# A change to a kernel

A Trainium2 kernel in raw Bass for eight cores. Each change is traced through the code before it is run; then its result is given, and at the end why.

## The inputs

From the reference program:

~~~python
kernel_name = 'mk_prb_d1_jaxref_r8_ec6bf3'
_drawn_inputs = setup_inputs
def setup_inputs(seed: int=0):
    np.random.seed(seed)
    _w = jnp.asarray
    def _L0_attn_setup():
        import jax, jax.numpy as jnp
        import numpy as np
        import math
        EMB = 128
        HEADS = 16
        B, S = (2, 256)
        key = jax.random.key(seed)
        k_x, k_wq, k_bq, k_wu, k_bu = jax.random.split(key, 5)
        lim = 1.0 / math.sqrt(EMB)
        x = jax.random.normal(k_x, (B, S, EMB), dtype=jnp.float32)
        wq = jax.random.uniform(k_wq, (EMB, EMB), jnp.float32, -lim, lim)
        bq = jax.random.uniform(k_bq, (EMB,), jnp.float32, -lim, lim)
        wu = jax.random.uniform(k_wu, (EMB, EMB), jnp.float32, -lim, lim)
        bu = jax.random.uniform(k_bu, (EMB,), jnp.float32, -lim, lim)
        return {'x': x, 'wq': wq, 'bq': bq, 'wu': wu, 'bu': bu}
    _L0_attn_in = _L0_attn_setup()
    def _L0_ffn_setup():
        import jax, jax.numpy as jnp
        import numpy as np
        D_IN, D_HID = (128, 512)
        def _ternary(key, shape):
            return jax.random.randint(key, shape, -1, 2).astype(jnp.float32)
        def _tlin(x, w, s):
            return jnp.einsum('bsi,oi->bso', x, w) * s
        key = jax.random.key(seed)
        ks = jax.random.split(key, 12)
        inv = lambda fan: 1.0 / np.sqrt(fan).astype(np.float32)
        return {'x': jax.random.normal(ks[0], (4, 256, D_IN), dtype=jnp.float32), 'w1_w': _ternary(ks[1], (D_HID, D_IN)), 'w1_s': jax.random.uniform(ks[2], (D_HID,), dtype=jnp.float32) * inv(D_IN), 'w2_w': _ternary(ks[3], (D_HID, D_IN)), 'w2_s': jax.random.uniform(ks[4], (D_HID,), dtype=jnp.float32) * inv(D_IN), 'h1_w': _ternary(ks[5], (D_HID, D_HID)), 'h1_s': jax.random.uniform(ks[6], (D_HID,), dtype=jnp.float32) * inv(D_HID), 'h2_w': _ternary(ks[7], (D_HID, D_HID)), 'h2_s': jax.random.uniform(ks[8], (D_HID,), dtype=jnp.float32) * inv(D_HID), 'w3_w': _ternary(ks[9], (D_IN, D_HID)), 'w3_s': jax.random.uniform(ks[10], (D_IN,), dtype=jnp.float32) * inv(D_HID)}
    _L0_ffn_in = _L0_ffn_setup()
    _d = {'L0_attn_x': _L0_attn_in['x'], 'L0_attn_wq': _L0_attn_in['wq'], 'L0_attn_bq': _L0_attn_in['bq'], 'L0_attn_wu': _L0_attn_in['wu'], 'L0_attn_bu': _L0_attn_in['bu'], 'L0_ffn_w1_w': _L0_ffn_in['w1_w'], 'L0_ffn_w1_s': _L0_ffn_in['w1_s'], 'L0_ffn_w2_w': _L0_ffn_in['w2_w'], 'L0_ffn_w2_s': _L0_ffn_in['w2_s'], 'L0_ffn_h1_w': _L0_ffn_in['h1_w'], 'L0_ffn_h1_s': _L0_ffn_in['h1_s'], 'L0_ffn_h2_w': _L0_ffn_in['h2_w'], 'L0_ffn_h2_s': _L0_ffn_in['h2_s'], 'L0_ffn_w3_w': _L0_ffn_in['w3_w'], 'L0_ffn_w3_s': _L0_ffn_in['w3_s']}
    _x0 = _d['L0_attn_x']
    _d['L0_attn_x'] = jax.random.normal(jax.random.fold_in(jax.random.key(seed), 1), (32, 256, 128), dtype=_x0.dtype)
    del _x0
    return _d
def setup_inputs(seed=0):
    import zlib
    import numpy as np
    out = dict(_drawn_inputs(seed))
    spreads = {}
    factors = {}
    for name, (base, spread) in spreads.items():
        noise = np.random.default_rng([zlib.crc32(name.encode()), seed]).standard_normal(out[name].shape)
        drawn = base * np.exp(spread * noise) if base else spread * noise
        out[name] = jnp.asarray(drawn.astype(out[name].dtype))
    for name, factor in factors.items():
        out[name] = (out[name] * factor).astype(out[name].dtype)
    return out
~~~

## The kernel

This version passes the check below. Parts that the changes do not touch are left out, as marked.

~~~python
from contextlib import ExitStack
import numpy as np
import concourse.bass as bass
from concourse import mybir
from concourse.alu_op_type import AluOpType as ALU
F32 = mybir.dt.float32
F32R = mybir.dt.float32r
I32 = mybir.dt.int32
I16 = mybir.dt.int16
ACT = mybir.ActivationFunctionType
AX = mybir.AxisListType
CORES = 8
BATCH, SEQ, EMB, HID = 32, 256, 128, 512
TOKENS = BATCH * SEQ // CORES
P = 128
HEADS = 16
HD = EMB // HEADS
NJ = EMB // HD
POS = SEQ
BLOCK_TOK = SEQ // NJ
EPS = 1e-5
SCORE_SCALE = 1.0 / float(np.sqrt(EMB))
TT = 512
TILES = TOKENS // TT
SUB = TT // P
SUBS = TOKENS // P
KB = HID // P
QUAD = 32
QUADS = P // QUAD
HALVES = QUAD // BLOCK_TOK
PARTS = QUAD // HD
CHUNKS = POS // P
GROUPS = SUBS * HALVES
PAIRS = NJ // CHUNKS
PAIR = CHUNKS * HD
UP = 0
# ... lines 37 to 39 left out
WCOLS = W3 + KB * P
SECTIONS = (UP, H1), (H1, H2), (H2, W3), (W3, WCOLS)
LOADS = (UP, UP + 2 * P), (UP + 2 * P, UP + 4 * P), (UP + 4 * P, H1), (H1, H2), (H2, W3), (W3, WCOLS)
UP_LOAD = 0, 1, 2, 2
SCALES, BIAS_U = 0, 4 * KB + 1
IDENT = BIAS_U + 1
SMALL_A = IDENT + P
WQ = SMALL_A
BIAS_Q = WQ + P
WU = BIAS_Q + P
SMALL = WU + P
LARGEST_EXPONENT = 60.0
E_RING = 3
UNITS = TILES * KB
UP_SLOTS = 3
SCORE_SLOTS = 3
WARM_UPS = 12
RING = 4
STORES = (0, 2), (2, 4), (4, 6), (6, 7), (7, 8)
def fast(nc, io, mem, sem, general):
    bank = mem["bank"]
# ... lines 61 to 64 left out
    q_full, v_flat, probs = mem["q_full"], mem["v_flat"], mem["probs"]
# ... lines 66 to 74 left out
    def keys(s):
        return moved_slots[s % RING][:, 0].rearrange("p (h c n) -> p h c n", h=HALVES, c=CHUNKS)
    def queries(s):
        return moved_slots[s % RING][:, 1].rearrange("p (h n) -> p h n", h=HALVES)
    def up_slot(k):
        return bank[:, 2 * (k % UP_SLOTS):2 * (k % UP_SLOTS) + 2]
    def hidden_bank(n):
        return bank[:, (4 + n) % 6]
    def score_slot(i):
        first = 2 * ((i + 1) % SCORE_SLOTS)
        return bank[:, first:first + 2]
    def sub_bank(s):
        return bank[:, 6 + s % 2]
    def weighted(s, h, c, g):
        return v_aug[:, s, g * HALVES + h].rearrange("p (v b) -> p b v", b=CHUNKS)[:, c]
    def flip_area(s):
        return sub_bank(s)[:, P:2 * P]
    def project_area(s):
        if s >= SUBS - 3:
            return bank[:, s - (SUBS - 3), 0:P]
        return sub_bank(s)[:, 2 * P:3 * P]
    with nc.Block() as block:
        @block.sync
        def _(sp):
            x = io["x"].rearrange("p (u s e) -> u p s e", u=TILES, s=SUB)
            def load_raw(n):
                first, end = LOADS[n]
                sp.dma_start(raw[:, first:end], io["weights"][:, first:end]).then_inc(sem[f"raw_loaded{n}"], 16)
            def move_turned(s):
                sp.wait_ge(sem["turned"], (CHUNKS + 1) * (s + 1))
                if s < 2:
                    sp.wait_ge(sem["up_done"], UNITS)
                elif s < RING:
                    sp.wait_ge(sem["hidden_done"], 2 * UNITS)
                else:
                    sp.wait_ge(sem["scores_done"], 2 * HALVES * (s - RING + 1))
                sp.dma_start(moved_slots[s % RING].bitcast(F32), turned[:, s % 2]).then_inc(sem[f"moved{s % RING}"], 16)
            def move_values(u):
                sp.wait_ge(sem["v_spread"], CHUNKS * (u + 1))
                if u == 0:
                    sp.wait_ge(sem["gated_high_done"], UNITS - 2)
                    sp.wait_ge(sem["gated_low_done"], UNITS - 2)
                    sp.wait_ge(sem["gated_low_pool"], 2)
                for n in range(P // BLOCK_TOK):
                    sp.dma_start(v_aug[:, u * SUB:(u + 1) * SUB, n, 0:PAIR], v_flat[n * BLOCK_TOK:(n + 1) * BLOCK_TOK, u].rearrange("t m s e -> t (m s) e")
                                 ).then_inc(sem[f"v_moved{u}"], 16)
            def store(first, end):
                if end > SUBS - 2:
                    sp.wait_ge(sem["tail_added"], end - (SUBS - 2))
                else:
                    sp.wait_ge(sem["attention_added"], end)
                sp.dma_start(io["out"][:, first * P:end * P], y_sum[:, first * P:end * P]).then_inc(sem["y_stored"], 16)
            sp.dma_start(x_nat[:, 0], x[0]).then_inc(sem["x_loaded0"], 16)
            sp.dma_start(mem["small"][:, 0:SMALL_A], io["small"][:, 0:SMALL_A]).then_inc(sem["small_a_loaded"], 16)
            sp.dma_start(x_nat[:, 1], x[1]).then_inc(sem["x_loaded1"], 16)
            load_raw(0)
            load_raw(1)
            load_raw(2)
            sp.wait_ge(sem["x_loaded0"], 16)
            load_raw(3)
            sp.dma_start(mem["small"][:, SMALL_A:SMALL], io["small"][:, SMALL_A:SMALL]).then_inc(sem["small_b_loaded"], 16)
            sp.dma_start(y_sum[:], io["xT"]).then_inc(sem["xT_loaded"], 16)
            load_raw(4)
            load_raw(5)
            for u in range(TILES):
                move_values(u)
            for s in range(SUBS):
                move_turned(s)
            for first, end in STORES:
                store(first, end)
            general["sync"](sp)
        @block.gpsimd
        def _(pool):
            pool.memset(mem["minus_half"][:], -0.5).then_inc(sem["const_set"], 1)
            pool.wait_ge(sem["const_set"], 1)
            def power(u):
                pool.wait_ge(sem["var_ready"], u + 1)
                nc.gpsimd.tensor_tensor(mem["rstd"][:, u], mem["var_eps"][:, u], mem["minus_half"][:], ALU.pow).then_inc(sem["rstd_ready"], 1)
            def round_up_weights(b):
                pool.wait_ge(sem[f"raw_loaded{UP_LOAD[b]}"], 16)
                at = UP + 2 * b * P
                nc.gpsimd.tensor_copy(w_hi[:, at:at + 2 * P], raw[:, at:at + 2 * P]).then_inc(sem["up_rounded"], 1)
            def round_weights(n):
                first, end = SECTIONS[n]
                pool.wait_ge(sem[f"raw_loaded{n + 2}"], 16)
                for at in range(first, end, HID):
                    if n == 1 and at == first + 3 * HID:
                        gated_high(1)
                        gated_low(1)
                    nc.gpsimd.tensor_copy(w_hi[:, at:at + HID], raw[:, at:at + HID]).then_inc(sem["w_rounded"], 1)
            def square_norms(u):
                pool.wait_ge(sem["q_added"], u + 1)
                q = q_full[:, u].rearrange("p s e -> p (s e)")
                nc.gpsimd.tensor_tensor(q_square[:, u], q, q, ALU.mult).then_inc(sem["squared"], 1)
                heads = q_square[:, u].rearrange("p (n d) -> p n d", d=HD)
                for step, half in enumerate((HD // 2, HD // 4, HD // 8)):
                    pool.wait_ge(sem["squared"], 4 * u + step + 1)
                    to = heads[:, :, 0:half] if half > 1 else mem["norms"][:, u * SUB * NJ:(u + 1) * SUB * NJ].unsqueeze(2)
                    nc.gpsimd.tensor_tensor(to, heads[:, :, 0:half], heads[:, :, half:2 * half], ALU.add).then_inc(sem["squared"], 1)
            def q_low(u):
                pool.wait_ge(sem["q_high_done"], u + 1)
                parts = q_parts[:, u].rearrange("p s j c d -> p (s j) c d")
                nc.gpsimd.tensor_tensor(parts[:, :, 1], q_full[:, u].rearrange("p s (j d) -> p (s j) d", d=HD), parts[:, :, 0].bitcast(F32),
                                        ALU.subtract).then_inc(sem["q_low_done"], 1)
            def gated_high(k):
                pool.wait_ge(sem["gated"], k + 1)
                nc.gpsimd.tensor_copy(up_hi[:, k // KB, k % KB], hf[:, k]).then_inc(sem["gated_high_pool"], 1)
            def gated_low(k):
                pool.wait_ge(sem["gated_high_pool"], k + 1)
                high, low = up_hi[:, k // KB, k % KB], up_lo[:, k // KB, k % KB]
                nc.gpsimd.tensor_tensor(low, hf[:, k], high.bitcast(F32), ALU.subtract).then_inc(sem["gated_low_pool"], 1)
            def set_ones():
                pool.wait_ge(sem["gated_high_done"], UNITS - 2)
                pool.wait_ge(sem["gated_low_done"], UNITS - 2)
                pool.wait_ge(sem["gated_low_pool"], 2)
                pool.memset(v_aug[:, :, :, PAIR:], 1.0).then_inc(sem["ones_set"], 1)
            power(0)
            round_up_weights(0)
            power(1)
            round_up_weights(2)
            round_up_weights(3)
            gated_high(0)
            gated_low(0)
            round_weights(1)
            round_weights(2)
            q_low(0)
            square_norms(0)
            q_low(1)
            square_norms(1)
            round_weights(3)
            set_ones()
            general["gpsimd"](pool)
        @block.vector
        def _(dve):
            dve.memset(mid_lo[:, 0, 0].bitcast(F32), 0.0).then_inc(sem["zeros_set"], 1)
            dve.memset(mem["ones_row"][:], 1.0).then_inc(sem["ones_ready"], 1)
            def statistics(u):
                dve.wait_ge(sem[f"x_loaded{u}"], 16)
                for s in range(SUB):
                    nc.vector.bn_stats(out=mem["stats"][:, u, s], in_=x_nat[:, u, s]).then_inc(sem["stats_done"], 1)
            def variance(u):
                dve.wait_ge(sem["stats_done"], SUB * (u + 1))
                for s in range(SUB):
                    nc.vector.bn_aggr(out=mem["moments"][:, u, s], in_=mem["stats"][:, u, s]).then_inc(sem["moments_done"], 1)
                dve.wait_ge(sem["moments_done"], SUB * (u + 1))
                nc.vector.tensor_scalar(mem["var_eps"][:, u], mem["moments"][:, u, :, 1], EPS, None, ALU.add).then_inc(sem["var_ready"], 1)
            def centre(s):
                dve.wait_ge(sem["moments_done"], s + 1)
                nc.vector.tensor_scalar(xn_nat[:, 0, s], x_nat[:, 0, s], mem["moments"][:, 0, s, 0:1], None, ALU.subtract).then_inc(sem["centred"], 1)
            def scale(s):
                dve.wait_ge(sem["rstd_ready"], 1)
                dve.wait_ge(sem["centred"], s + 1)
                nc.vector.tensor_scalar(xn_nat[:, 0, s], xn_nat[:, 0, s], mem["rstd"][:, 0, s:s + 1], None, ALU.mult).then_inc(sem["scaled"], 1)
            def normalise(u):
                dve.wait_ge(sem["moments_done"], SUB * (u + 1))
                dve.wait_ge(sem["rstd_ready"], u + 1)
                for s in range(SUB):
                    nc.vector.tensor_scalar(xn_nat[:, u, s], x_nat[:, u, s], mem["moments"][:, u, s, 0:1], mem["rstd"][:, u, s:s + 1],
                                            ALU.subtract, ALU.mult).then_inc(sem["normed"], 1)
            def xn_low(u):
                dve.wait_ge(sem["transposed"], u + 1)
                dve.wait_ge(sem["xn_hi_done"], u + 1)
                nc.vector.tensor_tensor(xn_lo[:, u], sub_bank(u), xn_hi[:, u].bitcast(F32), ALU.subtract).then_inc(sem["xn_lo_done"], 1)
            def add_bias_q(u):
                dve.wait_ge(sem["q_product"], u + 1)
                nc.vector.tensor_tensor(q_full[:, u], sub_bank(u).rearrange("p (s e) -> p s e", s=SUB),
                                        mem["bias_q"].unsqueeze(1).broadcast_to([P, SUB, P]), ALU.add).then_inc(sem["q_added"], 1)
            def gate(k):
                u, b = divmod(k, KB)
                dve.wait_ge(sem["silu_done"], k + 1)
                nc.vector.scalar_tensor_tensor(out=hf[:, k], in0=up_slot(k)[:, 1], scalar=scales[:, KB + b:KB + b + 1],
                                               in1=silu_out[:, k % UP_SLOTS], op0=ALU.mult, op1=ALU.mult).then_inc(sem["gated"], 1)
            def gated_low(k):
                dve.wait_ge(sem["gated_high_done"], k - 1)
                high, low = up_hi[:, k // KB, k % KB], up_lo[:, k // KB, k % KB]
                nc.vector.tensor_tensor(low, hf[:, k], high.bitcast(F32), ALU.subtract).then_inc(sem["gated_low_done"], 1)
# ... lines 251 to 260 left out
            def judge_weights(n):
                first, end = SECTIONS[n]
                dve.wait_ge(sem[f"raw_loaded{n + 2}"], 16)
                if n == 0:
                    dve.wait_ge(sem["raw_loaded0"], 16)
                    dve.wait_ge(sem["raw_loaded1"], 16)
                low_halves = raw[:, first:end].bitcast(I16).rearrange("p (w two) -> p w two", two=2)[:, :, 0]
                nc.vector.tensor_reduce(out=mem["low_bits"][:, n:n + 1], in_=low_halves, axis=AX.X, op=ALU.max, apply_absolute_value=True
                                        ).then_inc(sem["weights_judged"], 1)
            def worst_low_bits():
                dve.wait_ge(sem["weights_judged"], len(SECTIONS))
                nc.vector.tensor_reduce(out=mem["largest"][:, 1:2], in_=mem["low_bits"][:], axis=AX.X, op=ALU.max).then_inc(sem["worst_ready"], 1)
            def largest_norms():
                dve.wait_ge(sem["squared"], 4 * TILES)
                nc.vector.tensor_reduce(out=mem["largest"][:, 0:1], in_=mem["norms"][:], axis=AX.X, op=ALU.max).then_inc(sem["largest_done"], 1)
            def peak_score():
                dve.wait_ge(sem["largest_flipped"], 1)
                nc.vector.tensor_reduce(out=mem["peak"][:, 0:1], in_=flip_area(0)[0:1], axis=AX.X, op=ALU.max).then_inc(sem["peak_done"], 1)
            def shift():
                dve.wait_ge(sem["peak_spread"], 1)
                nc.vector.tensor_scalar(mem["shift"][:], project_area(0)[:, 0:1], -SCORE_SCALE, None, ALU.mult).then_inc(sem["shift_ready"], 1)
            def raise_flag():
                parts = mem["flag_parts"]
                dve.wait_ge(sem["worst_flipped"], 1)
                dve.wait_ge(sem["peak_done"], 1)
                nc.vector.tensor_reduce(out=mem["peak"][:, 1:2], in_=flip_area(1)[0:1], axis=AX.X, op=ALU.max).then_inc(sem["flag_steps"], 1)
                nc.vector.tensor_scalar(parts[:, 0:1], mem["peak"][:, 0:1], LARGEST_EXPONENT / SCORE_SCALE, None, ALU.is_le).then_inc(sem["flag_steps"], 1)
                dve.wait_ge(sem["flag_steps"], 2)
                nc.vector.scalar_tensor_tensor(out=parts[:, 1:2], in0=mem["peak"][:, 1:2], scalar=0.0, in1=parts[:, 0:1],
                                               op0=ALU.not_equal, op1=ALU.subtract).then_inc(sem["flag_steps"], 1)
                dve.wait_ge(sem["flag_steps"], 3)
                nc.vector.tensor_scalar(mem["flag"][:], parts[:, 1:2], -1.0, None, ALU.not_equal).then_inc(sem["flag_ready"], 1)
            def turn(s):
                src = q_parts[:, s // SUB, s % SUB].bitcast(F32)
                dve.wait_ge(sem["q_low_done"], s // SUB + 1)
                if s < 2:
                    dve.wait_ge(sem["transposed"], TILES)
                else:
                    dve.wait_ge(sem[f"moved{(s - 2) % RING}"], 16 * ((s - 2) // RING + 1))
                for c in range(CHUNKS):
                    nc.vector.transpose(turned[:, s % 2, 0].rearrange("p (h c t m) -> p c m h t", h=HALVES, c=CHUNKS, m=PAIRS)[:, c],
                                        src.rearrange("p (m b) c d -> p b m (c d)", b=CHUNKS)[:, c].unsqueeze(2).broadcast_to([P, PAIRS, 2, 2 * HD])).then_inc(sem["turned"], 1)
                nc.vector.transpose(turned[:, s % 2, 1].rearrange("p (h j t) -> p j h t", h=HALVES, j=NJ),
                                    src.unsqueeze(3).broadcast_to([P, NJ, 2, 2, HD])).then_inc(sem["turned"], 1)
            def turn_outputs(s):
                dve.wait_ge(sem["pv_done"], HALVES * (s + 1))
                nc.vector.transpose(o_tok[:, s % 2], sub_bank(s)).then_inc(sem["o_turned"], 1)
                by_head = o_tok[:, s % 2].rearrange("p (j v) -> p j v", v=QUAD)
                dve.wait_ge(sem["o_turned"], s + 1)
                nc.vector.reciprocal(o_inv[:, s % 2], by_head[:, :, HD]).then_inc(sem["o_inverted"], 1)
                dve.wait_ge(sem["o_inverted"], s + 1)
                if s >= 2:
                    dve.wait_ge(sem["o_flipped"], s - 1)
                nc.vector.tensor_tensor(o_nat[:, s % 2].rearrange("p (j d) -> p j d", d=HD), by_head[:, :, 0:HD],
                                        o_inv[:, s % 2].unsqueeze(2).broadcast_to([P, NJ, HD]), ALU.mult).then_inc(sem["o_normed"], 1)
            def features_out(s):
                dve.wait_ge(sem["o_flipped"], s + 1)
                if s >= 2:
                    dve.wait_ge(sem["projected"], s - 1)
                nc.vector.tensor_copy(o_feat[:, 0, (s % 2) * P:(s % 2 + 1) * P], flip_area(s)).then_inc(sem["o_copied"], 1)
            def add_attention(s):
                dve.wait_ge(sem["projected"], s + 1)
                dve.wait_ge(sem["ff_added"], s // SUB + 1)
                to = y_sum[:, s * P:(s + 1) * P]
                nc.vector.scalar_tensor_tensor(out=to, in0=project_area(s), scalar=mem["bias_u"], in1=to, op0=ALU.add, op1=ALU.add
                                               ).then_inc(sem["attention_added"], 1)
            def add_feed_forward(u):
                dve.wait_ge(sem["down_done"], u + 1)
                dve.wait_ge(sem["xT_loaded"], 16)
                to = y_sum[:, u * TT:(u + 1) * TT]
                nc.vector.scalar_tensor_tensor(out=to, in0=sub_bank(u), scalar=scales[:, 4 * KB:4 * KB + 1], in1=to, op0=ALU.mult, op1=ALU.add
                                               ).then_inc(sem["ff_added"], 1)
# ... lines 333 to 369 left out
                    judge_weights(2)
                    worst_low_bits()
                if n == 11:
                    peak_score()
                if n == 13:
                    shift()
                if n == 14:
                    raise_flag()
                hidden_low(n)
            turn(2)
            add_feed_forward(0)
            turn(3)
            add_feed_forward(1)
            for s in range(SUBS - 2):
                turn_outputs(s)
                if s == SUBS - 3:
                    ahead = dve.mark_branch_hint_location()
                    flag = general["flagged"](dve)
                features_out(s)
                if s + RING < SUBS:
                    turn(s + RING)
                add_attention(s)
            turn_outputs(SUBS - 2)
            turn_outputs(SUBS - 1)
            general["vector"](dve, flag, ahead)
        @block.scalar
        def _(act):
            def load_table(function):
                nc.scalar.activation(mem["table_row"][:], mem["ones_row"][0:1, 0:1], function).then_inc(sem["tables_loaded"], 1)
            def spread_values(u):
                act.wait_ge(sem["q_added"], u + 1)
                for c in range(CHUNKS):
                    nc.scalar.activation(v_flat[:, u].rearrange("p m s (d c) -> p c m s d", c=CHUNKS)[:, c], q_full[:, u].rearrange("p s (m c d) -> p c m s d", m=PAIRS, c=CHUNKS)[:, c],
                                         ACT.Identity).then_inc(sem["v_spread"], 1)
            def scale(s):
                act.wait_ge(sem["rstd_ready"], 1)
                act.wait_ge(sem["centred"], s + 1)
                nc.scalar.activation(xn_nat[:, 0, s], xn_nat[:, 0, s], ACT.Identity, scale=mem["rstd"][:, 0, s:s + 1]).then_inc(sem["scaled_act"], 1)
            def round_up_weights(b):
                act.wait_ge(sem[f"raw_loaded{UP_LOAD[b]}"], 16)
                at = UP + 2 * b * P
                nc.scalar.activation(w_hi[:, at:at + 2 * P], raw[:, at:at + 2 * P], ACT.Identity).then_inc(sem["up_rounded_act"], 1)
            def xn_high(u):
                act.wait_ge(sem["transposed"], u + 1)
                nc.scalar.activation(xn_hi[:, u], sub_bank(u), ACT.Identity).then_inc(sem["xn_hi_done"], 1)
            def xn_whole(u):
                act.wait_ge(sem["xn_lo_done"], u + 1)
                nc.scalar.activation(xn_full[:, u], sub_bank(u), ACT.Identity).then_inc(sem["xn_full_done"], 1)
            def silu(k):
                act.wait_ge(sem["up_done"], k + 1)
                if k >= UP_SLOTS:
                    act.wait_ge(sem["gated"], k - UP_SLOTS + 1)
                nc.scalar.activation(silu_out[:, k % UP_SLOTS], up_slot(k)[:, 0], ACT.Silu, scale=scales[:, k % KB:k % KB + 1]).then_inc(sem["silu_done"], 1)
            def gated_high(k):
                act.wait_ge(sem["gated"], k + 1)
                nc.scalar.activation(up_hi[:, k // KB, k % KB], hf[:, k], ACT.Identity).then_inc(sem["gated_high_done"], 1)
            def q_high(u):
                act.wait_ge(sem["q_added"], u + 1)
                nc.scalar.activation(q_parts[:, u].rearrange("p s j c d -> p (s j) c d")[:, :, 0], q_full[:, u].rearrange("p s (j d) -> p (s j) d", d=HD),
                                     ACT.Identity).then_inc(sem["q_high_done"], 1)
            def gelu(n):
                layer, k = divmod(n, UNITS)
                b = k % KB
                act.wait_ge(sem["hidden_done"], n + 1)
                nc.scalar.activation(hidden_bank(n), hidden_bank(n), ACT.Gelu, scale=scales[:, (2 + layer) * KB + b:(2 + layer) * KB + b + 1]
                                     ).then_inc(sem["gelu_done"], 1)
            def hidden_high(n):
                layer, k = divmod(n, UNITS)
                act.wait_ge(sem["gelu_done"], n + 1)
                if layer == 1:
                    act.wait_ge(sem["hidden_done"], UNITS)
                nc.scalar.activation(hidden_out[layer][0][:, k // KB, k % KB], hidden_bank(n), ACT.Identity).then_inc(sem["high_done"], 1)
            def exponents(n, half):
                act.wait_ge(sem["scores_done"], 2 * n + half + 1)
                if n == 0 and half == 0:
                    act.wait_ge(sem["shift_ready"], 1)
                if n >= E_RING and half == 0:
                    act.wait_ge(sem["pv_done"], n - E_RING + 1)
                nc.scalar.activation(probs[:, n % E_RING, half].rearrange("p g m -> p (g m)"), score_slot(2 * n + half).rearrange("p g n -> p (g n)"),
                                     ACT.Exp, bias=mem["shift"][:, 0:1], scale=SCORE_SCALE).then_inc(sem["exp_done"], 1)
            def last_features(s):
                act.wait_ge(sem["o_flipped"], s + 1)
                act.wait_ge(sem["projected"], s - 1)
                nc.scalar.activation(o_feat[:, 0, (s % 2) * P:(s % 2 + 1) * P], flip_area(s), ACT.Identity).then_inc(sem["tail_copied"], 1)
            def last_sums(s):
                act.wait_ge(sem["projected"], s + 1)
                nc.scalar.activation(y_sum[:, s * P:(s + 1) * P], project_area(s), ACT.Identity, bias=mem["bias_u"]).then_inc(sem["tail_added"], 1)
            def last_blocks():
                for s in (SUBS - 2, SUBS - 1):
                    last_features(s)
                    last_sums(s)
            act.wait_ge(sem["ones_ready"], 1)
            load_table(ACT.Silu)
            for s in range(SUB // 2, SUB):
                scale(s)
            xn_high(0)
            round_up_weights(1)
            for k in range(UNITS):
                silu(k)
                if k == 1:
                    xn_high(1)
                if KB <= k < 2 + KB:
                    gated_high(k - 2)
            act.wait_ge(sem["tables_loaded"], 1)
            load_table(ACT.Gelu)
            for k in range(KB, UNITS):
# ... lines 476 to 478 left out
                gelu(n)
                if n < 2 * UNITS - 1:
                    hidden_high(n)
                if n == 0:
                    xn_whole(1)
                if n == 3:
                    q_high(0)
                if n == 4:
                    q_high(1)
                if n == 5:
                    spread_values(0)
                if n == 6:
                    spread_values(1)
            act.wait_ge(sem["tables_loaded"], 2)
            load_table(ACT.Exp)
            for n in range(GROUPS):
                for half in range(2):
                    exponents(n, half)
            general["scalar"](act, last_blocks)
        @block.tensor
        def _(pe):
            def warm_up(times, to):
                for _ in range(times):
                    nc.tensor.matmul(to, zeros[:, 0:P], zeros, start=True, stop=True)
            def flip_inputs(u):
                for s in range(SUB) if u else (0, 2, 1, 3):
                    if u:
                        pe.wait_ge(sem["normed"], s + 1)
                    elif s < SUB // 2:
                        pe.wait_ge(sem["scaled"], s + 1)
                    else:
                        pe.wait_ge(sem["scaled_act"], s - SUB // 2 + 1)
                    last = nc.tensor.transpose(sub_bank(u)[:, s * P:(s + 1) * P], xn_nat[:, u, s], mem["ident"])
                last.then_inc(sem["transposed"], 1)
            def q_product(u):
                if u == 0:
                    pe.wait_ge(sem["small_b_loaded"], 16)
                pe.wait_ge(sem["xn_full_done"], u + 1)
                pe.wait_ge(sem["xn_hi_done"], u + 1)
                pe.wait_ge(sem["xn_lo_done"], u + 1)
                for s in range(SUB):
                    last = nc.tensor.matmul(sub_bank(u)[:, s * P:(s + 1) * P], xn_full[:, u, s * P:(s + 1) * P], mem["wq"], start=True, stop=True)
                last.then_inc(sem["q_product"], 1)
            def up(k):
                u, b = divmod(k, KB)
# ... lines 524 to 531 left out
                for n, a in enumerate((xn_hi, xn_lo)):
                    if b == 0 and n == 1:
                        pe.wait_ge(sem["xn_lo_done"], u + 1)
                    for half in range(2):
                        at = UP + (2 * b + half) * P
                        last = nc.tensor.matmul(up_slot(k)[:, half], w_hi[:, at:at + P], a[:, u], start=(n == 0), stop=(n == 1))
                last.then_inc(sem["up_done"], 1)
            def hidden(n):
                layer, k = divmod(n, UNITS)
# ... lines 541 to 547 left out
                for i in range(KB):
# ... lines 549 to 557 left out
                    for part, h in enumerate((high, low)):
                        last = nc.tensor.matmul(hidden_bank(n), w_hi[:, at + i * HID:at + i * HID + P], h[:, u, i], start=(i == 0 and part == 0),
                                                stop=(i == KB - 1 and part == 1))
                last.then_inc(sem["hidden_done"], 1)
            def down(u):
                if u == 0:
                    pe.wait_ge(sem["w_rounded"], 2 * KB + 1)
                    pe.wait_ge(sem["shift_ready"], 1)
                else:
                    pe.wait_ge(sem["flag_ready"], 1)
                for i in range(KB):
                    pe.wait_ge(sem["low_done"], UNITS + u * KB + i + 1)
                    for part, h in enumerate((up_hi, up_lo)):
                        last = nc.tensor.matmul(sub_bank(u), w_hi[:, W3 + i * P:W3 + (i + 1) * P], h[:, u, i], start=(i == 0 and part == 0),
                                                stop=(i == KB - 1 and part == 1))
                last.then_inc(sem["down_done"], 1)
            def flip_largest():
                pe.wait_ge(sem["largest_done"], 1)
                pe.wait_ge(sem["q_added"], 1)
                nc.tensor.transpose(flip_area(0)[0:1], mem["largest"][:, 0:1], mem["ident"]).then_inc(sem["largest_flipped"], 1)
            def spread_peak():
                pe.wait_ge(sem["peak_done"], 1)
                pe.wait_ge(sem["ones_ready"], 1)
                nc.tensor.matmul(project_area(0)[:, 0:1], mem["ones_row"][:], mem["peak"][:, 0:1], start=True, stop=True).then_inc(sem["peak_spread"], 1)
            def flip_worst():
                pe.wait_ge(sem["worst_ready"], 1)
                pe.wait_ge(sem["q_added"], 2)
                nc.tensor.transpose(flip_area(1)[0:1], mem["largest"][:, 1:2], mem["ident"]).then_inc(sem["worst_flipped"], 1)
            def scores(n, halves):
                s, h = divmod(n, HALVES)
                if h == 0:
                    pe.wait_ge(sem[f"moved{s % RING}"], 16 * (s // RING + 1))
                last = {}
                for c in range(CHUNKS):
                    for g in range(2 * halves[0], 2 * halves[-1] + 2):
                        rows = slice(g * QUAD, (g + 1) * QUAD)
                        to = score_slot(2 * n + g // 2)[:, g % 2, c * POS:(c + 1) * POS]
                        last = nc.tensor.matmul(to, keys(s)[rows, h, c], queries(s)[rows, h], start=True, stop=True)
                        if c == CHUNKS - 1 and g % 2 == 1:
                            last.then_inc(sem["scores_done"], 1)
            def weighted_values(n):
                s, h = divmod(n, HALVES)
                pe.wait_ge(sem["exp_done"], 2 * n + 2)
                if h == 0:
                    pe.wait_ge(sem[f"v_moved{s // SUB}"], 16 * (P // BLOCK_TOK))
                    if s == 0:
                        pe.wait_ge(sem["ones_set"], 1)
                    if s < 2:
                        pe.wait_ge(sem["ff_added"], s + 1)
                    elif s == SUBS - 1:
                        pe.wait_ge(sem["o_copied"], s - 1)
                    else:
                        pe.wait_ge(sem["attention_added"], s - 1)
                for c in range(CHUNKS):
                    for g in range(QUADS):
                        rows = slice(g * QUAD, (g + 1) * QUAD)
                        out = sub_bank(s)[rows].rearrange("p (j t) -> p j t", j=NJ)[:, :, h * BLOCK_TOK:(h + 1) * BLOCK_TOK]
                        last = nc.tensor.matmul(out, weighted(s, h, c, g), probs[:, n % E_RING, g // 2, g % 2, c * POS:(c + 1) * POS],
                                                start=(c == 0), stop=(c == CHUNKS - 1))
                last.then_inc(sem["pv_done"], 1)
            def flip_outputs(s):
                pe.wait_ge(sem["o_normed"], s + 1)
                nc.tensor.transpose(flip_area(s), o_nat[:, s % 2], mem["ident"]).then_inc(sem["o_flipped"], 1)
            def project(s):
                pe.wait_ge(sem["o_copied"], s + 1)
                if s == SUBS - 3:
                    pe.wait_ge(sem["exp_done"], 2 * GROUPS - 2)
                nc.tensor.matmul(project_area(s), mem["wu"], o_feat[:, 0, (s % 2) * P:(s % 2 + 1) * P], start=True, stop=True).then_inc(sem["projected"], 1)
            def old_sums(s):
                pe.wait_ge(sem["exp_done"], 2 * GROUPS)
                pe.wait_ge(sem["ff_added"], TILES)
                nc.tensor.matmul(project_area(s), mem["ident"], y_sum[:, s * P:(s + 1) * P], start=True, stop=False)
            def project_onto_sums(s):
                pe.wait_ge(sem["tail_copied"], s - (SUBS - 2) + 1)
                nc.tensor.matmul(project_area(s), mem["wu"], o_feat[:, 0, (s % 2) * P:(s % 2 + 1) * P], start=False, stop=True).then_inc(sem["projected"], 1)
            def last_blocks():
                project_onto_sums(SUBS - 2)
                flip_outputs(SUBS - 1)
                project_onto_sums(SUBS - 1)
            pe.wait_ge(sem["zeros_set"], 1)
            warm_up(WARM_UPS, bank[:, 3])
            pe.wait_ge(sem["small_a_loaded"], 16)
            flip_inputs(0)
            warm_up(2, bank[:, 3])
            for k in range(UNITS):
                up(k)
                if k == 1:
                    flip_inputs(1)
            for n in range(2 * UNITS - 1):
                hidden(n)
                if n == 2:
                    q_product(0)
# ... lines 650 to 653 left out
                if n == 12:
                    spread_peak()
                if n == 13:
                    flip_worst()
            pe.wait_ge(sem["low_done"], 12)
            scores(0, (0,))
            hidden(2 * UNITS - 1)
            pe.wait_ge(sem["low_done"], 14)
            scores(0, (1,))
            down(0)
            pe.wait_ge(sem["low_done"], 16)
            scores(1, (0,))
            pe.wait_ge(sem["exp_done"], 1)
            scores(1, (1,))
            down(1)
            for n in range(2, GROUPS):
                s, h = divmod(n, HALVES)
                if n == GROUPS - 2:
                    ahead = pe.mark_branch_hint_location()
                pe.wait_ge(sem["exp_done"], 2 * n - 1)
                scores(n, (0, 1))
                weighted_values(n - 2)
                if h == 0 and s >= 2:
                    flip_outputs(s - 2)
                if h == 1 and 2 <= s < SUBS - 1:
                    project(s - 2)
            project(SUBS - 3)
            weighted_values(GROUPS - 2)
            weighted_values(GROUPS - 1)
            flag = general["flagged"](pe)
            flip_outputs(SUBS - 2)
            old_sums(SUBS - 2)
            old_sums(SUBS - 1)
            general["tensor"](pe, flag, ahead, last_blocks)
def general_programs(nc, io, mem, sem):
    ring, pair, misc = mem["bank"][:, 0:4], mem["bank"][:, 4:6], mem["bank"][:, 6:8]
    xn, scales, y_sum = mem["xn_full"], mem["scales"], mem["y_sum"]
    raw = mem["raw"]
    hidden_a = mem["hf"][:].rearrange("p (u b) t -> p u b t", u=TILES)
    hidden_b = mem["probs"][:, 0:TILES].rearrange("p u i j t -> p u (i j) t")
    gate_out = mem["probs"][:, E_RING - 1, 0, 0]
    heads, values = mem["rows"][:, 0, 0].rearrange("p s e -> p (s e)").rearrange("p (h n) -> p h n", h=HALVES), mem["values"][:]
    row_probs, key_probs = (mem["probs"][:, 0, 0, half].rearrange("p (c k) -> p c k", c=CHUNKS) for half in range(2))
    o_tok, o_inv, o_nat, o_feat = mem["o_tok"][:, 0], mem["o_inv"][:, 0], mem["o_nat"][:, 0], mem["o_feat"][:, 0, 0:P]
    units = [(u, b) for u in range(TILES) for b in range(KB)]
    blocks = [(s, h, g) for s in range(SUBS) for h in range(HALVES) for g in range(QUADS)]
    per_sub = HALVES * QUADS
    hidden_layers = [(layer, u, b) for layer in range(2) for u, b in units]
    def s_(name):
        return sem["general_" + name]
    def flagged(engine):
        engine.wait_ge(sem["flag_ready"], 1)
        return engine.value_load(mem["flag"][0:1, 0:1])
    def sync(sp):
        flag = flagged(sp)
        sp.wait_ge(sem["y_stored"], 16 * len(STORES))
        with sp.If(flag != 0):
            sp.dma_start(y_sum[:], io["xT"]).then_inc(s_("xT_loaded"), 16)
            sp.wait_ge(s_("attention_added"), SUBS)
            sp.dma_start(io["out"], y_sum[:]).then_inc(s_("stored"), 16)
            sp.wait_ge(s_("stored"), 16)
    def gpsimd(pool):
        flag = flagged(pool)
        pool.wait_ge(sem["pv_done"], GROUPS)
        with pool.If(flag != 0):
            pool.memset(values, 1.0).then_inc(s_("ones_set"), 1)
    def tensor(pe, flag, ahead, last_blocks):
        def up(k, u, b):
            if k >= 1:
                pe.wait_ge(s_("gated"), k)
            for half in range(2):
                at = UP + (2 * b + half) * P
                last = nc.tensor.matmul(ring[:, half], raw[:, at:at + P], xn[:, u], start=True, stop=True)
            last.then_inc(s_("up_done"), 1)
        def hidden(n, layer, u, b):
            if n == 0:
                pe.wait_ge(s_("gated"), len(units))
            else:
                pe.wait_ge(s_("gelu_done"), n)
            h, at = ((hidden_a, H1), (hidden_b, H2))[layer]
            for i in range(KB):
                last = nc.tensor.matmul(ring[:, 0], raw[:, at + i * HID + b * P:at + i * HID + (b + 1) * P], h[:, u, i],
                                        start=(i == 0), stop=(i == KB - 1))
            last.then_inc(s_("hidden_done"), 1)
        def down(u):
            pe.wait_ge(s_("gelu_done"), len(hidden_layers))
            for i in range(KB):
                last = nc.tensor.matmul(pair[:, u], raw[:, W3 + i * P:W3 + (i + 1) * P], hidden_a[:, u, i], start=(i == 0), stop=(i == KB - 1))
            last.then_inc(s_("down_done"), 1)
        def one_block(n, s, h, g):
            rows = slice(g * QUAD, g * QUAD + HD)
# ... lines 745 to 748 left out
            for c in range(CHUNKS):
                last = nc.tensor.matmul(ring[:, 2, c * HD:(c + 1) * HD], heads[rows, h, c * P:(c + 1) * P], mem["ident"][rows, rows], start=True, stop=True)
            last.then_inc(s_("v_done"), 1)
            if n >= 1:
                pe.wait_ge(s_("exp_done"), CHUNKS * n)
            for c in range(CHUNKS):
                last = nc.tensor.matmul(ring[:, 0, c * POS:(c + 1) * POS], heads[rows, h, c * P:(c + 1) * P], heads[rows, h], start=True, stop=True)
            last.then_inc(s_("scores_done"), 1)
            pe.wait_ge(s_("exp_done"), CHUNKS * (n + 1))
            if n >= 1:
                pe.wait_ge(s_("probs_out"), n)
            for key in range(CHUNKS):
                for c in range(CHUNKS):
                    at = key * POS + c * P
                    last = nc.tensor.transpose(ring[:, 1, at:at + P], row_probs[:, c, key * P:(key + 1) * P], mem["ident"])
            last.then_inc(s_("flipped"), 1)
            pe.wait_ge(s_("probs_out"), n + 1)
            pe.wait_ge(s_("v_out"), n + 1)
# ... lines 767 to 769 left out
            for key in range(CHUNKS):
                last = nc.tensor.matmul(out, values[:, key], key_probs[:, key], start=(key == 0), stop=(key == CHUNKS - 1))
            last.then_inc(s_("pv_done"), 1)
        def project(s):
            pe.wait_ge(s_("o_normed"), s + 1)
            if s >= 1:
                pe.wait_ge(s_("o_copied"), s)
            nc.tensor.transpose(misc[:, 1, 0:P], o_nat, mem["ident"]).then_inc(s_("o_flipped"), 1)
            pe.wait_ge(s_("o_copied"), s + 1)
            if s >= 1:
                pe.wait_ge(s_("attention_added"), s)
            nc.tensor.matmul(ring[:, 3, 0:P], mem["wu"], o_feat, start=True, stop=True).then_inc(s_("projected"), 1)
        pe.br_eq(flag, 0, on_true="tensor_last", on_false="tensor_general").branch_hint(ahead)
        with nc.body("tensor_general", valid_engines=[pe.engine]):
# ... lines 784 to 799 left out
    def scalar(act, last_blocks):
        flag = flagged(act)
        act.br_eq(flag, 0, on_true="scalar_last", on_false="scalar_general")
        with nc.body("scalar_general", valid_engines=[act.engine]):
            last_blocks()
            for k, (u, b) in enumerate(units):
                act.wait_ge(s_("up_done"), k + 1)
                nc.scalar.activation(gate_out, ring[:, 0], ACT.Silu, scale=scales[:, b:b + 1]).then_inc(s_("silu_done"), 1)
            for n, (layer, u, b) in enumerate(hidden_layers):
                act.wait_ge(s_("hidden_done"), n + 1)
                at = (2 + layer) * KB + b
                nc.scalar.activation((hidden_b, hidden_a)[layer][:, u, b], ring[:, 0], ACT.Gelu, scale=scales[:, at:at + 1]).then_inc(s_("gelu_done"), 1)
            for n in range(len(blocks)):
                act.wait_ge(s_("shift_ready"), n + 1)
# ... lines 814 to 824 left out
        def gate(k, u, b):
            dve.wait_ge(s_("silu_done"), k + 1)
            nc.vector.scalar_tensor_tensor(out=hidden_a[:, u, b], in0=ring[:, 1], scalar=scales[:, KB + b:KB + b + 1], in1=gate_out,
                                           op0=ALU.mult, op1=ALU.mult).then_inc(s_("gated"), 1)
        def add_feed_forward(u):
            dve.wait_ge(s_("down_done"), u + 1)
            dve.wait_ge(s_("xT_loaded"), 16)
            to = y_sum[:, u * TT:(u + 1) * TT]
            nc.vector.scalar_tensor_tensor(out=to, in0=pair[:, u], scalar=scales[:, 4 * KB:4 * KB + 1], in1=to, op0=ALU.mult, op1=ALU.add
                                           ).then_inc(s_("ff_added"), 1)
        def turn_heads(s):
            if s >= 1:
                dve.wait_ge(s_("pv_done"), per_sub * s)
            src = mem["q_full"][:, s // SUB, s % SUB].rearrange("p (j d) -> p j d", d=HD).unsqueeze(2).broadcast_to([P, NJ, PARTS, HD])
            nc.vector.transpose(heads.rearrange("p h (j t) -> p j h t", j=NJ), src).then_inc(s_("heads_turned"), 1)
# ... lines 840 to 863 left out
            nc.vector.tensor_copy(o_feat, misc[:, 1, 0:P]).then_inc(s_("o_copied"), 1)
# ... lines 865 to 869 left out
        dve.br_eq(flag, 0, on_true="vector_end", on_false="vector_general").branch_hint(ahead)
# ... lines 871 to 883 left out
SEMS = ("x_loaded0 x_loaded1 small_a_loaded small_b_loaded raw_loaded0 raw_loaded1 raw_loaded2 raw_loaded3 raw_loaded4 raw_loaded5 xT_loaded y_stored zeros_set tables_loaded const_set "
# ... lines 885 to 889 left out
GENERAL_SEMS = [f"general_{n}" for n in (
    "xT_loaded stored up_done silu_done gated hidden_done gelu_done down_done ff_added heads_turned v_done v_out ones_set scores_done "
    "max_done shift_ready exp_done flipped probs_out pv_done o_turned o_inverted o_normed o_flipped o_copied projected attention_added").split()]
INPUTS = ("x", "xT", "weights", "small")
def build(nc, arrays):
    io = {n: nc.dram_tensor(f"in_{n}", arrays[f"in_{n}"].shape, F32, kind="ExternalInput").ap() for n in INPUTS}
    io["out"] = nc.dram_tensor("out_T", (EMB, TOKENS), F32, kind="ExternalOutput").ap()
    with ExitStack() as keep:
        mem = {}
        def sbuf(stack, name, shape, dtype=F32):
            mem[name] = stack.enter_context(nc.sbuf_tensor(name, shape, dtype))
        def psum(stack, name, shape):
            mem[name] = stack.enter_context(nc.psum_tensor(name, shape, F32))
# ... lines 903 to 907 left out
        for name, first, end in (("scales", SCALES, BIAS_U), ("bias_u", BIAS_U, IDENT), ("ident", IDENT, SMALL_A), ("wq", WQ, BIAS_Q),
                                 ("bias_q", BIAS_Q, WU), ("wu", WU, SMALL)):
            mem[name] = mem["small"][:, first:end]
        sem = {n: keep.enter_context(nc.semaphore(n)) for n in SEMS + GENERAL_SEMS}
# ... lines 912 to 926 left out
def kernel(L0_attn_x, L0_attn_wq, L0_attn_bq, L0_attn_wu, L0_attn_bu, L0_ffn_w1_w, L0_ffn_w1_s, L0_ffn_w2_w, L0_ffn_w2_s,
# ... lines 928 to 930 left out
    def laid(a):
        return np.ascontiguousarray(np.asarray(a))
    def inputs_down(w):
        return np.asarray(w).T.reshape(-1, P, w.shape[0]).transpose(1, 0, 2).reshape(P, -1)
    def columns(v):
        return np.asarray(v).reshape(-1, P).T
# ... lines 937 to 939 left out
    small += [np.eye(P, dtype=np.float32), np.asarray(L0_attn_wq).T, np.tile(np.asarray(L0_attn_bq), (P, 1)), np.asarray(L0_attn_wu).T]
# ... lines 941 to 948 left out
~~~

## The check

Each version is built for the chip and then run in the instruction-level simulator with its race detector on. The run must end, and the outputs must be finite and agree with the reference within bounds. A version can fail by a data race, a semaphore race, a deadlock, NaN or inf, wrong values, a read of memory that it has not written, or a refusal by the build. The simulator fills memory that was never written with NaN and refuses most reads of bytes that still belong to an earlier tile. The race detector takes semaphore waits and drains, with what follows from them, as order. Queue order serves between TensorE's matmuls and transposes, except in the row-tile case below; on another engine it does not order a compute instruction's write after an earlier compute instruction's read, whatever the distance. It also counts as data races, when nothing orders them, two engines on one PSUM bank and 32-partition quadrant, reads included; two matmuls from different row tiles of one tiling mode into one bank and quadrant; and two Pool instructions in which different Q7 cores both read or both write the same 16 partitions, the cores being counted from each operand's start partition. A wait on an engine's compute instruction covers its earlier compute instructions. Most reads of SBUF or PSUM bytes last written under another tensor's name are refused, padding included.

## Change 1, to the kernel above

~~~diff
--- before.py
+++ after.py
@@ -382,14 +382,15 @@
             add_feed_forward(1)
             for s in range(SUBS - 2):
                 turn_outputs(s)
-                if s == SUBS - 3:
-                    ahead = dve.mark_branch_hint_location()
-                    flag = general["flagged"](dve)
                 features_out(s)
                 if s + RING < SUBS:
                     turn(s + RING)
+                if s == SUBS - 3:
+                    turn_outputs(SUBS - 2)
                 add_attention(s)
-            turn_outputs(SUBS - 2)
+            ahead = dve.mark_branch_hint_location()
+            flag = general["flagged"](dve)
+            features_out(SUBS - 2)
             turn_outputs(SUBS - 1)
             general["vector"](dve, flag, ahead)
         @block.scalar
@@ -455,9 +456,9 @@
                 act.wait_ge(sem["projected"], s + 1)
                 nc.scalar.activation(y_sum[:, s * P:(s + 1) * P], project_area(s), ACT.Identity, bias=mem["bias_u"]).then_inc(sem["tail_added"], 1)
             def last_blocks():
-                for s in (SUBS - 2, SUBS - 1):
-                    last_features(s)
-                    last_sums(s)
+                last_sums(SUBS - 2)
+                last_features(SUBS - 1)
+                last_sums(SUBS - 1)
             act.wait_ge(sem["ones_ready"], 1)
             load_table(ACT.Silu)
             for s in range(SUB // 2, SUB):
@@ -615,6 +616,23 @@
                         last = nc.tensor.matmul(out, weighted(s, h, c, g), probs[:, n % E_RING, g // 2, g % 2, c * POS:(c + 1) * POS],
                                                 start=(c == 0), stop=(c == CHUNKS - 1))
                 last.then_inc(sem["pv_done"], 1)
+            def last_scores():
+                for c in range(CHUNKS):
+                    for g in range(QUADS):
+                        rows = slice(g * QUAD, (g + 1) * QUAD)
+                        to = score_slot(2 * GROUPS - 2 + c)[:, g % 2, g // 2 * POS:(g // 2 + 1) * POS]
+                        last = nc.tensor.matmul(to, keys(SUBS - 1)[rows, HALVES - 1, c], queries(SUBS - 1)[rows, HALVES - 1], start=True, stop=True)
+                    last.then_inc(sem["scores_done"], 1)
+            def last_values(c):
+                s, h = SUBS - 1, HALVES - 1
+                pe.wait_ge(sem["exp_done"], 2 * GROUPS - 1 + c)
+                for g in range(QUADS):
+                    rows = slice(g * QUAD, (g + 1) * QUAD)
+                    out = sub_bank(s)[rows].rearrange("p (j t) -> p j t", j=NJ)[:, :, h * BLOCK_TOK:(h + 1) * BLOCK_TOK]
+                    last = nc.tensor.matmul(out, weighted(s, h, c, g), probs[:, (GROUPS - 1) % E_RING, c, g % 2, g // 2 * POS:(g // 2 + 1) * POS],
+                                            start=(c == 0), stop=(c == CHUNKS - 1))
+                if c == CHUNKS - 1:
+                    last.then_inc(sem["pv_done"], 1)
             def flip_outputs(s):
                 pe.wait_ge(sem["o_normed"], s + 1)
                 nc.tensor.transpose(flip_area(s), o_nat[:, s % 2], mem["ident"]).then_inc(sem["o_flipped"], 1)
@@ -624,14 +642,16 @@
                     pe.wait_ge(sem["exp_done"], 2 * GROUPS - 2)
                 nc.tensor.matmul(project_area(s), mem["wu"], o_feat[:, 0, (s % 2) * P:(s % 2 + 1) * P], start=True, stop=True).then_inc(sem["projected"], 1)
             def old_sums(s):
-                pe.wait_ge(sem["exp_done"], 2 * GROUPS)
+                pe.wait_ge(sem["exp_done"], 2 * GROUPS - 2 if s == SUBS - 2 else 2 * GROUPS - 1)
                 pe.wait_ge(sem["ff_added"], TILES)
                 nc.tensor.matmul(project_area(s), mem["ident"], y_sum[:, s * P:(s + 1) * P], start=True, stop=False)
             def project_onto_sums(s):
-                pe.wait_ge(sem["tail_copied"], s - (SUBS - 2) + 1)
+                if s == SUBS - 1:
+                    pe.wait_ge(sem["tail_copied"], 1)
+                else:
+                    pe.wait_ge(sem["o_copied"], s + 1)
                 nc.tensor.matmul(project_area(s), mem["wu"], o_feat[:, 0, (s % 2) * P:(s % 2 + 1) * P], start=False, stop=True).then_inc(sem["projected"], 1)
             def last_blocks():
-                project_onto_sums(SUBS - 2)
                 flip_outputs(SUBS - 1)
                 project_onto_sums(SUBS - 1)
             pe.wait_ge(sem["zeros_set"], 1)
@@ -666,7 +686,7 @@
             pe.wait_ge(sem["exp_done"], 1)
             scores(1, (1,))
             down(1)
-            for n in range(2, GROUPS):
+            for n in range(2, GROUPS - 1):
                 s, h = divmod(n, HALVES)
                 if n == GROUPS - 2:
                     ahead = pe.mark_branch_hint_location()
@@ -677,12 +697,17 @@
                     flip_outputs(s - 2)
                 if h == 1 and 2 <= s < SUBS - 1:
                     project(s - 2)
+            weighted_values(GROUPS - 3)
+            pe.wait_ge(sem["exp_done"], 2 * GROUPS - 3)
+            last_scores()
             project(SUBS - 3)
             weighted_values(GROUPS - 2)
-            weighted_values(GROUPS - 1)
+            flip_outputs(SUBS - 2)
+            last_values(0)
+            old_sums(SUBS - 2)
             flag = general["flagged"](pe)
-            flip_outputs(SUBS - 2)
-            old_sums(SUBS - 2)
+            last_values(1)
+            project_onto_sums(SUBS - 2)
             old_sums(SUBS - 1)
             general["tensor"](pe, flag, ahead, last_blocks)
 def general_programs(nc, io, mem, sem):
~~~

### Trace

1. Hunks, in order.
 - Vector loop: the flag load moves after the loop; `turn_outputs(6)` comes before `add_attention(5)`; `features_out(6)` is new on this engine. Touches o_tok, o_nat, o_feat, bank 6, `o_copied`.
 - Scalar `last_blocks`: `last_features(6)` is dropped, so `tail_copied` reaches 1 only.
 - Tensor: new `last_scores` (banks 2 to 5, `scores_done`) and `last_values` (bank 7, `pv_done`).
 - `old_sums` and `project_onto_sums`: other wait values; `project_onto_sums(6)` leaves `last_blocks`.
 - Tensor loop ends at n=14; the tail is reordered.

2. Constants: SUBS=8, HALVES=2, GROUPS=16, CHUNKS=2, QUADS=4, QUAD=32, POS=256, SCORE_SLOTS=3, E_RING=3. `score_slot(i)` starts at bank `2 * ((i + 1) % 3)`. So i=27 has banks 2,3; i=28 banks 4,5; i=29 banks 0,1; i=30 banks 2,3; i=31 banks 4,5.

3. Does `last_scores` overwrite scores still being read? It follows `pe.wait_ge(sem["exp_done"], 2 * GROUPS - 3)`, which is 29. The exponents of i=27 are count 28 and those of i=28 are count 29. Both slots are free, so this is closed by that wait.

4. Which banks do the row tiles of `last_scores` write? The operands are `keys(SUBS - 1)[rows, HALVES - 1, c]` with rows = 32g to 32g+31, so K=32 and the row tile is g. Each output covers 128 partitions, all four quadrants. The destination is `score_slot(2 * GROUPS - 2 + c)[:, g % 2, g // 2 * POS:...]`. For c=0:
 - g=0: bank 2, columns 0 to 255
 - g=1: bank 3, columns 0 to 255
 - g=2: bank 2, columns 256 to 511
 - g=3: bank 3, columns 256 to 511
For c=1 the same happens in banks 4 and 5. Row tiles 0 and 2 share bank 2, and row tiles 1 and 3 share bank 3.

5. Did the earlier `scores` share banks likewise? Its destination is `score_slot(2 * n + g // 2)[:, g % 2, c * POS:(c + 1) * POS]`. For n=14, i=28: g=0 has bank 4, g=1 bank 5; i=29: g=2 has bank 0, g=3 bank 1. The two values of c return to the same bank with the same g. Each row tile had its own bank within a group, so the new layout truly changes this property.

6. Does anything order g=0 and g=2 of `last_scores`? Between them in the queue stands only the g=1 matmul. The function has no wait inside, and its only increment follows g=3. The Trainium skill, in its PSUM page, says that different row tiles cannot access one PSUM bank at the same time, that software must synchronise them, and that two such writes of one tiling mode into one bank and quadrant raise a collision at 4 or more fp32 columns per matmul. Queue order therefore does not serve here. The tiling mode is the same for all four (32 rows, 128 columns). This is a data race on every schedule in which `last_scores` runs, and it runs unconditionally before the branch.

7. Is the content of the new layout right? `exponents(15, half)` turns slot 30+half into `probs[:, 0, half]`, element for element. `last_values(c)` reads `probs[:, 15 % 3, c, g % 2, g // 2 * POS:...]`, which matches chunk c, row group g. It waits for `exp_done` 31 and then 32. The values are consistent.

8. Do the start flags of `last_values` survive? c=0 starts in bank 7, quadrant g; c=1 accumulates there. Between them stand `old_sums(6)` in bank 1 and nothing in bank 7, since `flip_outputs(6)` (bank 6) comes earlier. The h=0 columns lose only bits, not data. These matmuls have K=128 and separate output quadrants, so no row tiles meet.

9. Counts of `pv_done`: the loop n=2..14 gives weighted values 0 to 12, then 13, 14, and `last_values(1)` the sixteenth. `turn_outputs(6)` waits for 14, `turn_outputs(7)` for 16. `exponents(15, 0)` waits for 13, which frees ring slot 0 after group 12. Nothing is missing.

10. Can the tail deadlock? Vector: `features_out(5)` needs `o_flipped` 6, issued by `flip_outputs(5)` at n=14. `turn_outputs(6)` needs `pv_done` 14 and `o_flipped` 5. `add_attention(5)` needs `projected` 6, from `project(5)`, whose `o_copied` 6 comes earlier. `features_out(6)` needs `o_flipped` 7 and `projected` 5; `project_onto_sums(6)` needs `o_copied` 7. Each increment precedes its waiter without a cycle in the printed lines. Flag readiness belongs to `down(1)`'s earlier wait.

11. Reuse in the vector reorder: `turn_outputs(6)` rewrites o_tok half 0, last read by the product of block 4. `features_out(5)` waits for `o_flipped` 6, which needs `o_normed` 6 on the vector engine, covering that earlier product. `features_out(6)` rewrites the o_feat half read by `project(4)`, closed by `projected` 5. Bank 6 has no tensor work between the sixth flip and its copy.

12. Tail banks: `old_sums(6)` takes bank 1, slot i=29, released at `exp_done` 30. `old_sums(7)` takes bank 2, slot i=30, released at 31. The exponents left then read only banks 4,5, so these are separate. `last_features(7)` waits for `projected` 6, the last reader of the o_feat half it writes, and its single `tail_copied` meets the wait for 1.

13. Left out: parts of the general programs and of the vector and tensor bodies. They do not stand between the matmuls of `last_scores`, which is printed whole.

14. Weighing: the waits, counts and data layout of the reordered tail hold. The one fault found is certain: row tiles 0 and 2 write bank 2 (1 and 3 write bank 3, and likewise banks 4 and 5) in the same quadrants with nothing ordering them. The run is expected to be stopped by the race detector at `last_scores`.

Verdict before the run: it fails with a data race (chance of passing: 4 in 100).

### Result

The version failed with a data race.

~~~text
PsumBankConflict: PSUM bank conflict (core 0): PE WRITE(bank) and the earlier PE WRITE(bank) both use PSUM bank 2, partitions 0-31, and nothing orders them: the earlier instruction is PE instruction #453 and engine PE is only synchronized with PE instructions through #433. PSUM collision: two Tensor Engine matmuls from different row tiles (stationary operands at SBUF partitions 0 and 64, tiling mode 32x128) write the same PSUM bank quadrant (partitions 0-127 and 0-127) without ordering. The PE array runs different row tiles of one tiling mode concurrently; on trn2 this is NRT error 1004 (PSUM_COLLISION) at 4 or more fp32 columns per matmul and silently wrong sums at 1-2 columns.
Prior Instruction I-2332 :  PE Matmult wait:S[exp_done]>=29 out=[dt.float32@bank_set+1024:[[4096, 128], [1, 256]]] in=[dt.float32r@mid_hi_set+2816:[[4096, 32], [1, 256]], dt.float32r@mid_hi_set+768:[[4096, 32], [1, 128]]] start_tensor_calc=True stop_tensor_calc=True tile_size=(32, 128) tile_position=(0, 0) 
Current Instruction I-2334 :  PE Matmult out=[dt.float32@bank_set+1280:[[4096, 128], [1, 256]]] in=[dt.float32r@mid_hi_set+264960:[[4096, 32], [1, 256]], dt.float32r@mid_hi_set+262912:[[4096, 32], [1, 128]]] start_tensor_calc=True stop_tensor_calc=True tile_size=(32, 128) tile_position=(64, 0) 
~~~

## Trying a fix

Steps 4 and 6 found it: in bank 2, PE #453 (partition 0, g=0) precedes the current matmul (partition 64, g=2) with no ordering. Each row tile needs its own bank. Dividing halves by row group instead of chunk supplies this in all four banks and keeps the values split.

~~~diff
--- before.py
+++ after.py
@@ -618,19 +618,21 @@
                 last.then_inc(sem["pv_done"], 1)
             def last_scores():
+                for half in range(2):
+                    for c in range(CHUNKS):
+                        for g in (2 * half, 2 * half + 1):
+                            rows = slice(g * QUAD, (g + 1) * QUAD)
+                            to = score_slot(2 * GROUPS - 2 + half)[:, g % 2, c * POS:(c + 1) * POS]
+                            last = nc.tensor.matmul(to, keys(SUBS - 1)[rows, HALVES - 1, c], queries(SUBS - 1)[rows, HALVES - 1], start=True, stop=True)
+                    last.then_inc(sem["scores_done"], 1)
+            def last_values(half):
+                s, h = SUBS - 1, HALVES - 1
+                pe.wait_ge(sem["exp_done"], 2 * GROUPS - 1 + half)
                 for c in range(CHUNKS):
-                    for g in range(QUADS):
+                    for g in (2 * half, 2 * half + 1):
                         rows = slice(g * QUAD, (g + 1) * QUAD)
-                        to = score_slot(2 * GROUPS - 2 + c)[:, g % 2, g // 2 * POS:(g // 2 + 1) * POS]
-                        last = nc.tensor.matmul(to, keys(SUBS - 1)[rows, HALVES - 1, c], queries(SUBS - 1)[rows, HALVES - 1], start=True, stop=True)
-                    last.then_inc(sem["scores_done"], 1)
-            def last_values(c):
-                s, h = SUBS - 1, HALVES - 1
-                pe.wait_ge(sem["exp_done"], 2 * GROUPS - 1 + c)
-                for g in range(QUADS):
-                    rows = slice(g * QUAD, (g + 1) * QUAD)
-                    out = sub_bank(s)[rows].rearrange("p (j t) -> p j t", j=NJ)[:, :, h * BLOCK_TOK:(h + 1) * BLOCK_TOK]
-                    last = nc.tensor.matmul(out, weighted(s, h, c, g), probs[:, (GROUPS - 1) % E_RING, c, g % 2, g // 2 * POS:(g // 2 + 1) * POS],
-                                            start=(c == 0), stop=(c == CHUNKS - 1))
-                if c == CHUNKS - 1:
+                        out = sub_bank(s)[rows].rearrange("p (j t) -> p j t", j=NJ)[:, :, h * BLOCK_TOK:(h + 1) * BLOCK_TOK]
+                        last = nc.tensor.matmul(out, weighted(s, h, c, g), probs[:, (GROUPS - 1) % E_RING, half, g % 2, c * POS:(c + 1) * POS],
+                                                start=(c == 0), stop=(c == CHUNKS - 1))
+                if half == 1:
                     last.then_inc(sem["pv_done"], 1)
             def flip_outputs(s):
~~~

Row tiles 0 to 3 now write banks 2, 3, 4 and 5, one each, and the wait for 29 orders them after the earlier groups. Each half still signals once, and the values of two quadrants need only that half's exponents. Totals of `scores_done` and `pv_done` stay 32 and 16. The new risk is a mismatch of score and value layout, which the matching indices exclude. A fault in the reordered tail or left-out general arms could still show. Chance of passing: 88 in 100.

The patched version passed the check.

The run confirms the patch, though not on a chip. It cures the fault: no two row tiles of the last group share a bank, and no wait is added. It gives up the division by key chunk; each half now covers two row groups. "Each row tile needs its own bank" is too strong: a wait between the tiles would also serve. "orders them after the earlier groups" leaves out slot 29, whose banks 0 and 1 they do not write.

## Why change 1 failed

Row tiles of one tiling mode run concurrently, so two of them may not write one PSUM bank and quadrant without a wait or an explicit drain between them, even at disjoint columns; the PSUM page of the Trainium skill leaves that order to software. Before the change, `score_slot(2 * n + g // 2)[:, g % 2, ...]` gave each row group a bank of its own. A chip would be harmed: error 1004 comes from 4 fp32 columns up, and these outputs have 256.

The trace in hindsight. The forecast before the failing run was right. Step 6 decided it, on the banks from step 4. Step 11 is false as worded: "Bank 6 has no tensor work between the sixth flip and its copy." The sixth flip is `flip_outputs(5)`, in bank 7, and `weighted_values(GROUPS - 3)` writes bank 6 soon after it; the bank 6 flip of block 6 is the seventh. The protection claimed does hold for that seventh flip.

The failing run stopped in `last_scores`, so by itself it settles nothing about steps 8 to 12. The patched version keeps the order of the vector and tensor tail and passed, which agrees with steps 9, 10 and 12. Its second half of exponents reads banks 4 and 5. It accumulates both chunks inside one call of `last_values`, so it does not test step 8's accumulation across `old_sums(6)`, nor the chunk layout of step 7. Step 13 set left-out lines aside and the verdict did not rest on them.

To carry over. When a change re-lays the outputs of matmuls from different row tiles of one tiling mode, list the bank for every row tile and check that no two row tiles share a bank and quadrant without a wait or an explicit drain between them, even at disjoint columns.
